# Cross-attention stage: new order of evacuating context projection pieces, probability copies, output turn and LayerNorm work on the tensor, scalar and vector engines

A Trainium2 kernel in raw Bass, reviewed for correctness before it was run.

## The reference

~~~python
import numpy as np
import jax
import jax.numpy as jnp
def _softmax(x, axis=-1):
    return jax.nn.softmax(x, axis=axis)
def _gelu(x):
    return jax.nn.gelu(x, approximate=True)
def _silu(x):
    return jax.nn.silu(x)
def _sigmoid(x):
    return jax.nn.sigmoid(x)
def _layernorm(x, axis=-1, eps=1e-05):
    m = jnp.mean(x, axis=axis, keepdims=True)
    v = jnp.var(x, axis=axis, keepdims=True)
    return (x - m) / jnp.sqrt(v + eps)
def _scatter_add(tgt, idx, src, axis=0):
    return tgt.at[idx].add(src)
def _segment_sum(src, seg, n):
    return jax.ops.segment_sum(src, seg, n)
kernel_name = 'mk_pixart_seq_d1_seqx_r2_af0890'
def setup_inputs(seed: int=0):
    np.random.seed(seed)
    _w = jnp.asarray
    def _rec_inputs():
        import jax
        import jax.numpy as jnp
        _rk = jax.random.key(seed)
        x = -0.0002928 + 1 * jax.random.normal(jax.random.fold_in(_rk, 1), (16, 100, 512), jnp.float32)
        _lenS = 100 - jax.random.randint(jax.random.fold_in(_rk, 7), (16,), 0, max(1, 100 // 4) + 1, jnp.int32)
        _lenS2 = 722 - jax.random.randint(jax.random.fold_in(_rk, 8), (16,), 0, max(1, 722 // 4) + 1, jnp.int32)
        cond_1024 = 0.0061147 + 1.02565 * jax.random.normal(jax.random.fold_in(_rk, 11), (16, 512), jnp.float32)
        _ctx_1024P = jax.random.normal(jax.random.fold_in(_rk, 12), (16, 16, 512), jnp.float32)
        _ctx_1024c = jax.random.dirichlet(jax.random.fold_in(_rk, 512), 0.3 * jnp.ones((16,), jnp.float32), (16, 722))
        _ctx_1024t = jnp.einsum('bsk,bkd->bsd', _ctx_1024c, _ctx_1024P)
        _ctx_1024t = _ctx_1024t * jax.lax.rsqrt(jnp.mean(jnp.square(_ctx_1024t)) + 1e-12) * 0.953939
        ctx_1024 = -0.00265004 + 0.998804 * (_ctx_1024t + 0.3 * jax.random.normal(jax.random.fold_in(_rk, 612), (16, 722, 512), jnp.float32))
        return (x, cond_1024, ctx_1024)
    x, cond_1024, ctx_1024 = _rec_inputs()
    def _L0_xcond_setup():
        import jax, jax.numpy as jnp
        import numpy as np
        LN_EPS = 1e-06
        def _ln(x):
            mu = jnp.mean(x, axis=-1, keepdims=True)
            var = jnp.var(x, axis=-1, keepdims=True)
            return (x - mu) * jax.lax.rsqrt(var + LN_EPS)
        key = jax.random.key(seed)
        H, NH = (512, 16)
        B, N, S = (4, 512, 77)
        MLP = int(H * 4.0)
        ks = jax.random.split(key, 20)
        s = 1.0 / np.sqrt(H)
        return {'x': jax.random.normal(ks[0], (B, N, H), jnp.float32), 'c': jax.random.normal(ks[1], (B, H), jnp.float32), 'context': jax.random.normal(ks[2], (B, S, H), jnp.float32), 'W_mod': jax.random.normal(ks[3], (H, 6 * H), jnp.float32) * s, 'b_mod': jnp.zeros((6 * H,), jnp.float32), 'W_qkv': jax.random.normal(ks[4], (H, 3 * H), jnp.float32) * s, 'b_qkv': jnp.zeros((3 * H,), jnp.float32), 'W_proj': jax.random.normal(ks[5], (H, H), jnp.float32) * s, 'b_proj': jnp.zeros((H,), jnp.float32), 'W_qc': jax.random.normal(ks[6], (H, H), jnp.float32) * s, 'b_qc': jnp.zeros((H,), jnp.float32), 'W_kvc': jax.random.normal(ks[7], (H, 2 * H), jnp.float32) * s, 'b_kvc': jnp.zeros((2 * H,), jnp.float32), 'W_cproj': jax.random.normal(ks[8], (H, H), jnp.float32) * s, 'b_cproj': jnp.zeros((H,), jnp.float32), 'W_mlp1': jax.random.normal(ks[9], (H, MLP), jnp.float32) * s, 'b_mlp1': jnp.zeros((MLP,), jnp.float32), 'W_mlp2': jax.random.normal(ks[10], (MLP, H), jnp.float32) * (1.0 / np.sqrt(MLP)), 'b_mlp2': jnp.zeros((H,), jnp.float32)}
    _L0_xcond_all = _L0_xcond_setup()
    _L0_xcond_in = {k: v for k, v in _L0_xcond_all.items() if k in ('W_mod', 'b_mod', 'W_qkv', 'b_qkv', 'W_proj', 'b_proj', 'W_qc', 'b_qc', 'W_kvc', 'b_kvc', 'W_cproj', 'b_cproj', 'W_mlp1', 'b_mlp1', 'W_mlp2', 'b_mlp2')}
    del _L0_xcond_all
    return {'x': x, 'cond_1024': cond_1024, 'ctx_1024': ctx_1024, 'L0_xcond_W_mod': _L0_xcond_in['W_mod'], 'L0_xcond_b_mod': _L0_xcond_in['b_mod'], 'L0_xcond_W_qkv': _L0_xcond_in['W_qkv'], 'L0_xcond_b_qkv': _L0_xcond_in['b_qkv'], 'L0_xcond_W_proj': _L0_xcond_in['W_proj'], 'L0_xcond_b_proj': _L0_xcond_in['b_proj'], 'L0_xcond_W_qc': _L0_xcond_in['W_qc'], 'L0_xcond_b_qc': _L0_xcond_in['b_qc'], 'L0_xcond_W_kvc': _L0_xcond_in['W_kvc'], 'L0_xcond_b_kvc': _L0_xcond_in['b_kvc'], 'L0_xcond_W_cproj': _L0_xcond_in['W_cproj'], 'L0_xcond_b_cproj': _L0_xcond_in['b_cproj'], 'L0_xcond_W_mlp1': _L0_xcond_in['W_mlp1'], 'L0_xcond_b_mlp1': _L0_xcond_in['b_mlp1'], 'L0_xcond_W_mlp2': _L0_xcond_in['W_mlp2'], 'L0_xcond_b_mlp2': _L0_xcond_in['b_mlp2']}
def reference(x, cond_1024, ctx_1024, L0_xcond_W_mod, L0_xcond_b_mod, L0_xcond_W_qkv, L0_xcond_b_qkv, L0_xcond_W_proj, L0_xcond_b_proj, L0_xcond_W_qc, L0_xcond_b_qc, L0_xcond_W_kvc, L0_xcond_b_kvc, L0_xcond_W_cproj, L0_xcond_b_cproj, L0_xcond_W_mlp1, L0_xcond_b_mlp1, L0_xcond_W_mlp2, L0_xcond_b_mlp2):
    import jax
    import jax.numpy as jnp
    def _L0_xcond_ref(x, c, context, W_mod, b_mod, W_qkv, b_qkv, W_proj, b_proj, W_qc, b_qc, W_kvc, b_kvc, W_cproj, b_cproj, W_mlp1, b_mlp1, W_mlp2, b_mlp2):
        import jax, jax.numpy as jnp
        import numpy as np
        LN_EPS = 1e-06
        def _ln(x):
            mu = jnp.mean(x, axis=-1, keepdims=True)
            var = jnp.var(x, axis=-1, keepdims=True)
            return (x - mu) * jax.lax.rsqrt(var + LN_EPS)
        B, N, H = x.shape
        NH = 16
        hd = H // NH
        scale = hd ** (-0.5)
        c_proj = jax.nn.silu(c) @ W_mod + b_mod
        shift_a, scale_a, gate_a, shift_m, scale_m, gate_m = jnp.split(c_proj, 6, axis=-1)
        def modulate(t, shift, sc):
            return t * (1 + sc[:, None]) + shift[:, None]
        x_norm = modulate(_ln(x), shift_a, scale_a)
        qkv = x_norm @ W_qkv + b_qkv
        q, k, v = jnp.split(qkv, 3, axis=-1)
        q = q.reshape(B, N, NH, hd).transpose(0, 2, 1, 3)
        k = k.reshape(B, N, NH, hd).transpose(0, 2, 1, 3)
        v = v.reshape(B, N, NH, hd).transpose(0, 2, 1, 3)
        attn_w = jax.nn.softmax(jnp.einsum('bhqd,bhkd->bhqk', q, k) * scale, axis=-1)
        attn_out = jnp.einsum('bhqk,bhkd->bhqd', attn_w, v)
        attn_out = attn_out.transpose(0, 2, 1, 3).reshape(B, N, H)
        attn_out = attn_out @ W_proj + b_proj
        x = x + gate_a[:, None] * attn_out
        S = context.shape[1]
        q_c = _ln(x) @ W_qc + b_qc
        kv_c = _ln(context) @ W_kvc + b_kvc
        k_c, v_c = jnp.split(kv_c, 2, axis=-1)
        q_c = q_c.reshape(B, N, NH, hd).transpose(0, 2, 1, 3)
        k_c = k_c.reshape(B, S, NH, hd).transpose(0, 2, 1, 3)
        v_c = v_c.reshape(B, S, NH, hd).transpose(0, 2, 1, 3)
        c_attn_w = jax.nn.softmax(jnp.einsum('bhqd,bhsd->bhqs', q_c, k_c) * scale, axis=-1)
        c_attn_out = jnp.einsum('bhqs,bhsd->bhqd', c_attn_w, v_c)
        c_attn_out = c_attn_out.transpose(0, 2, 1, 3).reshape(B, N, H)
        c_attn_out = c_attn_out @ W_cproj + b_cproj
        x = x + c_attn_out
        x_norm2 = modulate(_ln(x), shift_m, scale_m)
        h = jax.nn.gelu(x_norm2 @ W_mlp1 + b_mlp1)
        h = h @ W_mlp2 + b_mlp2
        x = x + gate_m[:, None] * h
        return x
    x = _L0_xcond_ref(x, cond_1024, ctx_1024, L0_xcond_W_mod, L0_xcond_b_mod, L0_xcond_W_qkv, L0_xcond_b_qkv, L0_xcond_W_proj, L0_xcond_b_proj, L0_xcond_W_qc, L0_xcond_b_qc, L0_xcond_W_kvc, L0_xcond_b_kvc, L0_xcond_W_cproj, L0_xcond_b_cproj, L0_xcond_W_mlp1, L0_xcond_b_mlp1, L0_xcond_W_mlp2, L0_xcond_b_mlp2)
    return x
_drawn_inputs = setup_inputs
def setup_inputs(seed=0):
    import zlib
    import numpy as np
    out = dict(_drawn_inputs(seed))
    spreads = {'L0_xcond_b_mod': (0.0, 0.1),
     'L0_xcond_b_qkv': (0.0, 0.1),
     'L0_xcond_b_proj': (0.0, 0.1),
     'L0_xcond_b_qc': (0.0, 0.572),
     'L0_xcond_b_kvc': (0.0, 0.1),
     'L0_xcond_b_cproj': (0.0, 0.1),
     'L0_xcond_b_mlp1': (0.0, 0.1),
     'L0_xcond_b_mlp2': (0.0, 0.1)}
    factors = {}
    for name, (base, spread) in spreads.items():
        noise = np.random.default_rng([zlib.crc32(name.encode()), seed]).standard_normal(out[name].shape)
        drawn = base * np.exp(spread * noise) if base else spread * noise
        out[name] = jnp.asarray(drawn.astype(out[name].dtype))
    for name, factor in factors.items():
        out[name] = (out[name] * factor).astype(out[name].dtype)
    return out
~~~

## The kernel before

This version passed the check below.

Parts that the change does not touch are left out, as marked.

~~~python
from contextlib import ExitStack
import concourse.bass as bass
from concourse import mybir
F32 = mybir.dt.float32
F32R = mybir.dt.float32r
I32 = mybir.dt.int32
ALU = mybir.AluOpType
ACT = mybir.ActivationFunctionType
AX = mybir.AxisListType
P = 128
B, N, D = 16, 100, 512
S = 722
NH, HD = 16, 32
MLP = 4 * D
FC = D // P
MC = MLP // P
GROUP_BATCHES = 4
GROUPS = B // GROUP_BATCHES
GT = GROUP_BATCHES * N
SCALE = float(HD) ** -0.5
LN_EPS = 1e-6
RSQRT_SEED = 0x5F3759DF
NEWTON_ROUNDS = 3
SEED_STEPS = 3
NEWTON_STEPS = 1 + 4 * NEWTON_ROUNDS
BIAS_OF = {}
# ... lines 27 to 31 left out
BIAS_COLS = _at
# ... lines 33 to 62 left out
class Shared:
    def __init__(self, nc, ctx):
        def sb(name, shape, dt=F32):
            return ctx.enter_context(nc.sbuf_tensor(name, shape, dt))
# ... lines 67 to 74 left out
        self.consts = ctx.enter_context(nc.semaphore("consts"))
        self.kv_landed = [ctx.enter_context(nc.semaphore(f"kv_landed{i}")) for i in range(2)]
# ... lines 77 to 79 left out
def self_attention_stage(nc, sh, dram):
    GJ = GROUP_BATCHES
    UNITS = 2 * GJ
    chunks = [("mod", 0), ("mod", 1), ("qkv", 0), ("qkv", 1), ("qkv", 2), ("mod", 2), ("proj", 0), ("qc", 0)]
    with ExitStack() as ctx:
        def sb(name, shape, dt=F32):
            return ctx.enter_context(nc.sbuf_tensor(name, shape, dt))
        def sem(name):
            return ctx.enter_context(nc.semaphore(name))
        bank = ctx.enter_context(nc.psum_tensor("bank1", [P, 8, 512], F32))
# ... lines 90 to 171 left out
        def _(pe):
# ... lines 173 to 188 left out
            with pe.Fori(0, GROUPS) as g:
# ... lines 190 to 227 left out
                def turn_probs(u):
                    pe.wait_ge(exp_done, UNITS * g + u + 1)
                    if u == 0:
                        pe.wait_ge(xm_ready, GJ * g + GJ)
                    else:
                        pe.wait_ge(p_copied, UNITS * g + u)
                    for h in range(8):
# ... lines 235 to 255 left out
                for u in range(UNITS):
# ... lines 257 to 260 left out
                    turn_probs(u)
                    if u >= 3 and u % 2:
                        turn_att((u - 3) // 2)
                weigh(UNITS - 1)
# ... lines 265 to 279 left out
                for j in range(GJ):
                    pe.wait_ge(ln_b, GJ * g + j + 1)
                    if j < 2:
                        pe.wait_ge(p_copied, UNITS * g + UNITS)
                    else:
                        pe.wait_ge(xn_lo, GJ * g + j - 1)
                    for f in range(FC):
# ... lines 287 to 296 left out
        def _(act):
# ... lines 298 to 306 left out
            with act.Fori(0, GROUPS) as g:
# ... lines 308 to 322 left out
                def copy_probs(u):
                    act.wait_ge(p_turned, UNITS * g + u + 1)
                    act.wait_ge(pv_mm, UNITS * g + (u - 1 if u >= 2 else 0))
                    act.activation(prob_t[u % 2][:], bank[0:N, 4:6, 0:4 * N], ACT.Copy).then_inc(p_copied, 1)
                for u in range(UNITS):
# ... lines 328 to 332 left out
                for f in range(FC):
                    act.wait_ge(proj_mm, FC * g + f + 1)
                    act.wait_ge(x1_ready, FC * g + (f - 1 if f >= 2 else 0))
                    for j in range(GJ):
                        last = act.activation(gated[f % 2][:, j * N:(j + 1) * N], bank[:, f, j * N:(j + 1) * N],
# ... lines 338 to 343 left out
                for f in range(FC):
                    act.wait_ge(q_mm, FC * g + f + 1)
                    act.wait_ge(q_split, 2 * FC * g + (2 * f - 2 if f >= 2 else 0))
                    act.activation(q32[f % 2][:], bank[:, f, 0:GT], ACT.Identity, bias=sh.b_qc_scaled[:, f:f + 1],
                                   scale=SCALE).then_inc(q32_done, 1)
        @block.vector
        def _(dve):
# ... lines 351 to 353 left out
            for k, (kind, q) in enumerate(chunks):
                if kind == "mod":
# ... lines 356 to 359 left out
                    m += 1
                else:
                    dve.wait_ge(w_hi_done, w + 1)
                    sl = slice(q * 512, (q + 1) * 512)
# ... lines 364 to 371 left out
            with dve.Fori(0, GROUPS) as g:
# ... lines 373 to 396 left out
                def soften(u):
# ... lines 398 to 400 left out
                    dve.wait_ge(top_done, UNITS * g + u + 1)
                    dve.wait_ge(p_turned, UNITS * g + (u - 1 if u >= 2 else 0))
                    dve.tensor_tensor(prob[u % 2][:].rearrange("p (b h) k -> p b h k", b=2), s,
                                      top[:, u % 2, :].rearrange("p (b h) -> p b h", b=2).unsqueeze(3).to_broadcast([N, 2, 4, N]),
                                      ALU.subtract).then_inc(sub_done, 1)
                def normalise(u):
                    o = bank[0:N, 6, 0:8 * (HD + 1)].rearrange("p (h d) -> p h d", h=8)
                    heads = att[(u // 2) % 2][:].rearrange("p (f q r d) -> p q r f d", f=4, q=2, r=2)[:, u % 2]
# ... lines 409 to 411 left out
                    dve.wait_ge(recip_done, UNITS * g + u + 1)
                    dve.wait_ge(att_turned, GJ * g + (j - 1 if j >= 2 else 0))
                    dve.tensor_tensor(heads, o[:, :, 0:HD].rearrange("p (r f) d -> p r f d", r=2),
                                      recip[:, u % 2, :].rearrange("p (r f) -> p r f", r=2).unsqueeze(3).to_broadcast([N, 2, 4, HD]),
# ... lines 416 to 427 left out
                for u in range(UNITS):
                    soften(u)
                    if u >= 2:
                        normalise(u - 2)
                    if u >= 4 and u % 2 == 0:
                        split_att((u - 4) // 2)
                normalise(UNITS - 2)
                split_att(GJ - 2)
                normalise(UNITS - 1)
                split_att(GJ - 1)
                for f in range(FC):
# ... lines 439 to 471 left out
            pool.memset(v[:, :, :, HD:HD + 1], 1.0).then_inc(ones_set, 1)
            pool.wait_ge(sh.consts, 48)
            pool.wait_ge(mod_one, 1)
            pool.wait_ge(gate_bias, 2)
            with pool.Fori(0, GROUPS) as g:
                pool.wait_ge(ln_a, GJ * g)
                pool.dma_start(x_tok[:], dram["x_tok"][:, bass.ds(g * GJ, GJ), :]).then_inc(x_landed, 16)
                wait_apart(pool, sh.consts, gated_done, FC * g)
                pool.tensor_copy(gp[:, 0:12, :], sh.mod[:, 0:12, bass.ds(g * GJ, GJ)]).then_inc(gp_ready, 1)
                pool.tensor_copy(gp[:, 12:16, :], sh.gate_bias[:, 0:4, bass.ds(g * GJ, GJ)]).then_inc(gp_ready, 1)
                wait_apart(pool, sh.consts, seed_a, SEED_STEPS * g + SEED_STEPS)
                newton_rsqrt(pool, sh.consts, newton_a, NEWTON_STEPS * g, mean_var[:], var_eps[:], rstd[:], newton_work[:], neg_mean[:])
                wait_apart(pool, sh.consts, seed_b, SEED_STEPS * g + SEED_STEPS)
                newton_rsqrt(pool, sh.consts, newton_b, NEWTON_STEPS * g, mean_var[:], var_eps[:], rstd[:], newton_work[:], neg_mean[:])
def cross_attention_stage(nc, sh, dram):
    TILES = [(t * P, min(P, S - t * P)) for t in range((S + P - 1) // P)]
    CT = len(TILES)
    HALF = S // 2
    WIDE = HALF + 1
    V_UNITS = [(t, c) for t in range(CT) for c in range(FC)]
    V_SLOTS = [4, 5, 6, 7, 12, 13, 14, 15]
    V_SHARE = len(V_UNITS) // len(V_SLOTS)
    SLOTS = {0: ["K2a"], 1: ["K2b"], 2: ["K3a"], 3: ["K3b", "T0"], 8: ["T5", "K0a"], 9: ["K0b"], 10: ["K1a"], 11: ["K1b"]}
    for _i, _s in enumerate(V_SLOTS):
        SLOTS[_s] = [f"T{_s - 3}"] if _s < 8 else []
        SLOTS[_s] += [f"V{t}{c}" for t, c in V_UNITS[_i * V_SHARE:(_i + 1) * V_SHARE]]
    ENDS = {s: [x[:2] if x[0] == "V" else x for x in work if x[0] != "V" or int(x[2]) == FC - 1]
            for s, work in SLOTS.items()}
    ORDER = [x for s in range(NH) for x in ENDS[s]]
    LATE = 4
    SPLIT = [x for x in ORDER if x[0] != "V"]
    VS = [x for x in ORDER if x[0] == "V"]
    BIG = [x for x in ORDER if x[0] != "T"]
    def pieces_done(b, x):
        return len(ORDER) * (b + 1) - LATE + ORDER.index(x) + 1
    def splits_done(b, x):
        return len(SPLIT) * (b + 1) - LATE + SPLIT.index(x) + 1
    def vs_done(b, x):
        return len(VS) * (b + 1) + VS.index(x) + 1
    with ExitStack() as ctx:
        def sb(name, shape, dt=F32):
            return ctx.enter_context(nc.sbuf_tensor(name, shape, dt))
        def sem(name):
            return ctx.enter_context(nc.semaphore(name))
        bank = ctx.enter_context(nc.psum_tensor("bank2", [P, 8, 512], F32))
        PROBS_T, PIECES, OUT, TURNED = 2, 4, 6, 7
        wkv_hi = sb("wkv_hi", [P, FC, 2 * D], F32R)
        wkv_lo = sb("wkv_lo", [P, FC, 2 * D], F32R)
        c_raw = sb("c_raw", [P, CT, D])
        c_norm = sb("c_norm", [P, CT, D])
        c_hi = sb("c_hi", [P, FC, S], F32R)
        c_lo = sb("c_lo", [P, FC, S], F32R)
        stats = sb("stats2", [P, CT, 6])
        mean_var = sb("mean_var2", [P, CT, 2])
        var_eps = sb("var_eps2", [P, CT])
        half_bits = sb("half_bits2", [P, CT], I32)
        rstd = sb("rstd2", [P, CT])
        newton_work = sb("newton_work2", [P, CT])
        neg_mean = sb("neg_mean2", [P, CT])
        k_hi = sb("k_hi", [P, 2, S], F32R)
        k_lo = sb("k_lo", [P, 2, S], F32R)
        k_stack = sb("k_stack", [3 * HD, NH, S + 1], F32R)
        q_stack = sb("q_stack", [3 * HD, NH, N], F32R)
        v_next = sb("v_next", [P, CT, D])
        v_now = sb("v_now", [P, CT, D])
        neg_top = sb("neg_top", [N, NH])
        total = sb("total", [N, NH])
        recip = sb("recip2", [N, NH])
        prob = [sb(f"prob2_{i}", [N, S]) for i in range(2)]
        prob_t = [sb(f"prob_t2_{i}", [P, CT, N]) for i in range(4)]
        out_t = sb("out_t", [P, FC, N])
        att = sb("att2", [N, D])
        w_hi_done, w_lo_done, cleared = sem("w_hi_done2"), sem("w_lo_done2"), sem("cleared")
        ctx_landed = [sem(f"ctx_landed{t}") for t in range(CT)]
        k_landed = [sem(f"k_landed{f}") for f in range(FC)]
        q_landed = [sem(f"q_landed{i}") for i in range(2)]
# ... lines 548 to 550 left out
        piece_mm, hi_done, lo_done, v_copied = (sem(n) for n in ("piece_mm", "hi_done", "lo_done", "v_copied2"))
        v_moved = [sem(f"v_moved{i}") for i in range(2)]
        s_mm, top_done, exp_done, p_turned, p_copied_dve, p_copied_act, pv_mm = (
            sem(n) for n in ("s_mm2", "top_done2", "exp_done2", "p_turned2", "p_copied_dve", "p_copied_act", "pv_mm2"))
        recip_done, out_taken, out_turned, att_ready = (
            sem(n) for n in ("recip_done2", "out_taken", "out_turned", "att_ready2"))
        mod_landed = [sem(f"mod_landed{i}") for i in range(2)]
        mod_mm, mod_added = sem("mod_mm2"), sem("mod_added2")
        def steps(eng, step, modulation=None):
            step(-1)
            if modulation:
                modulation()
            step(0)
            with eng.Fori(1, B - 2) as b:
                step(b)
            step(B - 2, last_ln=True)
            step(B - 1, last_ln=True, last=True)
        def own(b, last, x):
            if x in ORDER[:LATE]:
                return not is_first(b)
            return not last
        def is_first(b):
            return isinstance(b, int) and b < 0
        def is_int(b, n):
            return isinstance(b, int) and b == n
        def piece_bank(x):
            return TURNED if x[0] == "T" else PIECES + BIG.index(x) % 2
        block = ctx.enter_context(nc.Block())
        @block.sync
        def _(sp):
            def load_ctx(m, t):
                at, n = TILES[t]
                sp.dma_start(c_raw[0:n, t, :], dram["ctx"][bass.ds(m, 1), at:at + n, :].rearrange("b s d -> (b s) d")
                             ).then_inc(ctx_landed[t], 16)
            def load_q(b, half):
                hs = slice(8 * half, 8 * half + 8)
                for i, name in enumerate(("q_hi", "q_hi", "q_lo")):
                    sp.dma_start(q_stack[i * HD:(i + 1) * HD, hs, :].bitcast(F32),
                                 dram[name].rearrange("(h d) t -> d h t", d=HD)[:, hs, bass.ds(b * N, N)]
                                 ).then_inc(q_landed[half], 16)
# ... lines 591 to 596 left out
            def step(b, last_ln=False, last=False):
                first = is_first(b)
                if not first:
                    sp.wait_ge(s_mm, NH * b)
                    load_q(b, 1)
                if not last_ln:
                    for t in range(CT):
                        sp.wait_ge(ctx_normed, CT * (b + 2))
                        load_ctx(b + 2, t)
                if not first:
                    wait_apart(sp, sh.consts, lo_done, splits_done(b, "K2b"))
                    if not is_int(b, 0):
                        sp.wait_ge(s_mm, NH * b - 4)
                    stack_k(2)
                    sp.wait_ge(lo_done, splits_done(b, "K3b"))
                    stack_k(3)
                    if not is_int(b, 0):
                        sp.wait_ge(att_ready, b)
                        sp.dma_start(dram["att"][:, bass.ds(b - 1, 1), :].rearrange("p b d -> p (b d)"), att[:]
# ... lines 616 to 623 left out
            def load_modulation():
# ... lines 625 to 627 left out
                sp.dma_start(sh.raw[:, 1], dram["w_cproj"]).then_inc(mod_landed[1], 16)
            for t in range(CT):
                load_ctx(0, t)
            for q in range(2):
                sp.wait_ge(w_lo_done, q + 1)
                sp.dma_start(sh.raw[:, q], dram["w_mod"][:, :, (3 + q) * 512:(4 + q) * 512]).then_inc(mod_landed[q], 16)
            steps(sp, step, load_modulation)
            sp.wait_ge(att_ready, B)
            sp.dma_start(dram["att"][:, B - 1, :], att[:]).then_inc(att_stored, 16)
            sp.wait_ge(att_stored, 16 * B)
            sp.wait_ge(mod_landed[1], 32)
        @block.tensor
        def _(pe):
            pe.wait_ge(w_lo_done, 2)
            pe.wait_ge(cleared, 3)
            def bank_freed(b, x):
                if x[0] == "T":
                    if x != "T0":
                        pe.wait_ge(lo_done, splits_done(b, f"T{int(x[1]) - 1}"))
                    elif not is_first(b) and not is_int(b, 0):
                        pe.wait_ge(att_ready, b)
                    return
                at = BIG.index(x)
                if is_first(b) and at < LATE + 2:
                    return
                before, its_step = BIG[at - 2], (b if at >= 2 else b - 1)
                if before[0] == "V":
                    pe.wait_ge(v_copied, vs_done(its_step, before))
                else:
                    pe.wait_ge(lo_done, splits_done(its_step, before))
            def piece(b, x):
                if x[0] == "T":
                    t = int(x[1])
                    n = TILES[t][1]
                    bank_freed(b, x)
                    pe.wait_ge(ctx_normed, CT * (b + 1) + t + 1)
                    for c in range(FC):
                        mm = pe.transpose(bank[:, TURNED, c * P:c * P + n], c_norm[0:n, t, c * P:(c + 1) * P], sh.ident[0:n, 0:n])
                elif x[0] == "V":
                    t, c = int(x[1]), int(x[2])
                    at_t, n = TILES[t]
                    out = bank[0:n, piece_bank(x[:2]), :]
# ... lines 670 to 675 left out
                    if c < FC - 1:
                        return
                else:
                    f, half = int(x[1]), "ab".index(x[2])
                    at_k = half * (S - WIDE)
                    bank_freed(b, x)
# ... lines 682 to 687 left out
            def scores(b, h):
                if h % 8 == 0:
                    pe.wait_ge(q_landed[h // 8], 48 * (b + 1))
                if h % 4 == 0:
                    pe.wait_ge(k_landed[h // 4], 192 * (b + 1))
                if not (is_int(b, 0) and h == 0):
                    pe.wait_ge(exp_done, NH * b + h)
                for half in range(2):
# ... lines 696 to 698 left out
            def turn_probs(n, h):
                pe.wait_ge(exp_done, n + 1)
                if not is_int(n, 0):
                    pe.wait_ge(p_copied_dve, n)
                    pe.wait_ge(p_copied_act, n)
                for t, (at, rows) in enumerate(TILES):
                    mm = pe.transpose(bank[0:rows, PROBS_T + t // 3, (t % 3) * N:(t % 3 + 1) * N],
                                      prob[h % 2][:, at:at + rows], sh.ident[0:N, 0:N])
                mm.then_inc(p_turned, 1)
            def weigh(b, g):
                pe.wait_ge(p_copied_dve, NH * b + 4 * g + 4)
                pe.wait_ge(p_copied_act, NH * b + 4 * g + 4)
                if g % 2 == 0:
                    pe.wait_ge(v_moved[g // 2], b + 1)
                if g == 0 and not is_int(b, 0):
                    pe.wait_ge(out_taken, b)
                for t, (at, rows) in enumerate(TILES):
                    for j in range(4):
                        h = 4 * g + j
                        mm = pe.matmul(bank[j * HD:(j + 1) * HD, OUT, g * N:(g + 1) * N], v_now[0:rows, t, h * HD:(h + 1) * HD],
                                       prob_t[j][0:rows, t, :], start=(t == 0), stop=(t == CT - 1), tile_position=(0, j * HD))
                mm.then_inc(pv_mm, 1)
            def turn_out(b, t5_step):
                pe.wait_ge(out_taken, b + 1)
                pe.wait_ge(lo_done, splits_done(t5_step, "T5"))
                for f in range(FC):
                    mm = pe.transpose(bank[0:N, TURNED, f * P:(f + 1) * P], out_t[:, f, :], sh.ident)
                mm.then_inc(out_turned, 1)
            def step(b, last_ln=False, last=False):
                for s in range(NH):
                    if not is_first(b):
                        scores(b, s)
                        if s >= 1:
                            turn_probs(NH * b + s - 1, s - 1)
                        elif not is_int(b, 0):
                            turn_probs(NH * b - 1, NH - 1)
                    for x in SLOTS[s]:
                        if own(b, last, x):
                            piece(b, x)
                    if is_first(b):
                        continue
                    if s % 4 == 0 and s > 0:
                        weigh(b, s // 4 - 1)
                    elif s == 0 and not is_int(b, 0):
                        weigh(b - 1, 3)
                    if s == 2 and not is_int(b, 0):
                        turn_out(b - 1, b - 1)
            def modulation():
                for m in range(3):
                    pe.wait_ge(mod_landed[m % 2], 16 * (m // 2 + 1))
                    if m == 2:
                        pe.wait_ge(mod_added, 1)
                    for f in range(4):
                        for c in range(FC):
                            mm = pe.matmul(bank[:, OUT + m % 2, f * B:(f + 1) * B], sh.raw[:, m % 2, c, f * P:(f + 1) * P],
                                           sh.silu[:, c, :], start=(c == 0), stop=(c == FC - 1))
                    mm.then_inc(mod_mm, 1)
                pe.wait_ge(mod_added, 3)
            steps(pe, step, modulation)
            turn_probs(NH * B - 1, NH - 1)
            weigh(B - 1, 3)
            turn_out(B - 1, B - 2)
        @block.scalar
        def _(act):
            for q in range(2):
                act.wait_ge(sh.kv_landed[q], 16)
                act.activation(wkv_hi[:, :, q * 512:(q + 1) * 512], sh.raw[:, q], ACT.Copy).then_inc(w_hi_done, 1)
            def take(b, x):
                src = bank[:, piece_bank(x), :]
                act.wait_ge(piece_mm, pieces_done(b, x))
                if x[0] == "T":
                    at, n = TILES[int(x[1])]
                    act.activation(c_hi[:, :, at:at + n], src.rearrange("p (c s) -> p c s", c=FC)[:, :, 0:n],
                                   ACT.Copy).then_inc(hi_done, 1)
                elif x[0] == "V":
                    n = TILES[int(x[1])][1]
                    if x == "V0":
                        act.wait_ge(v_moved[1], b + 1)
                        act.wait_ge(v_moved[0], b + 1)
                    act.activation(v_next[0:n, int(x[1]), :], src[0:n, :], ACT.Copy).then_inc(v_copied, 1)
                else:
                    f, half = int(x[1]), "ab".index(x[2])
                    if half == 0 and not (is_first(b)) and f < 2:
                        act.wait_ge(k_landed[f + 2], 192 * (b + 1))
                    if half == 0 and f >= 2:
                        act.wait_ge(k_landed[f - 2], 192 * (b + 1))
                    act.activation(k_hi[:, f % 2, half * HALF:(half + 1) * HALF], src[:, half:half + HALF],
                                   ACT.Identity, bias=sh.b("kc", f)).then_inc(hi_done, 1)
            def soften(b, h):
                act.wait_ge(top_done, NH * b + h + 1)
                if not (is_int(b, 0) and h < 2):
                    act.wait_ge(p_turned, NH * b + h - 1)
                if h % 8 == 0 and not is_int(b, 0):
                    act.wait_ge(recip_done, 2 * b - 1 + h // 8)
                act.activation(prob[h % 2][:].rearrange("p (a k) -> p a k", a=2), bank[0:N, 0:2, 1:1 + HALF], ACT.Exp,
                               bias=neg_top[:, h:h + 1], accum_out=total[:, h:h + 1]).then_inc(exp_done, 1)
            def copy_probs(b, h):
                act.wait_ge(p_turned, NH * b + h + 1)
                if not (is_int(b, 0) and h < 4):
                    act.wait_ge(pv_mm, 4 * b + h // 4)
                act.activation(prob_t[h % 4][:, 3:6, :], bank[:, PROBS_T + 1, 0:3 * N].rearrange("p (t q) -> p t q", t=3),
                               ACT.Copy).then_inc(p_copied_act, 1)
            def step(b, last_ln=False, last=False):
                for s in range(NH):
                    if not is_first(b):
                        if s >= 1:
                            copy_probs(b, s - 1)
                        elif not is_int(b, 0):
                            copy_probs(b - 1, NH - 1)
                        soften(b, s)
                    for x in ENDS[s]:
                        if own(b, last, x):
                            take(b, x)
            act.wait_ge(cleared, 3)
            steps(act, step)
            copy_probs(B - 1, NH - 1)
        @block.vector
        def _(dve):
            for q in range(2):
                sl = slice(q * 512, (q + 1) * 512)
                dve.wait_ge(w_hi_done, q + 1)
                dve.tensor_tensor(wkv_lo[:, :, sl], sh.raw[:, q], wkv_hi[:, :, sl].bitcast(F32), ALU.subtract).then_inc(w_lo_done, 1)
            dve.memset(bank[:, PROBS_T + 1, :], 0.0).then_inc(cleared, 1)
            def ln_stats(m, t):
                n = TILES[t][1]
                dve.wait_ge(ctx_landed[t], 16 * (m + 1))
                dve.bn_stats(stats[0:n, t, :], c_raw[0:n, t, :]).then_inc(st_done, 1)
            def ln_seed(m):
                dve.wait_ge(st_done, CT * (m + 1))
                if not is_int(m, 0):
                    wait_apart(dve, sh.consts, ctx_normed, CT * m)
                for t in range(CT):
                    n = TILES[t][1]
                    dve.bn_aggr(mean_var[0:n, t, :], stats[0:n, t, :]).then_inc(mv_done, 1)
                dve.wait_ge(mv_done, CT * (m + 1))
                seed_rsqrt(dve, seed_done, SEED_STEPS * m, mean_var[:], var_eps[:], half_bits[:], rstd[:])
            def take(b, x):
                if x[0] == "V":
                    return
                src = bank[:, piece_bank(x), :]
                dve.wait_ge(hi_done, splits_done(b, x))
                if x[0] == "T":
                    at, n = TILES[int(x[1])]
                    dve.tensor_tensor(c_lo[:, :, at:at + n], src.rearrange("p (c s) -> p c s", c=FC)[:, :, 0:n],
                                      c_hi[:, :, at:at + n].bitcast(F32), ALU.subtract).then_inc(lo_done, 1)
                else:
                    f, half = int(x[1]), "ab".index(x[2])
                    sl = slice(half * HALF, (half + 1) * HALF)
                    dve.scalar_tensor_tensor(out=k_lo[:, f % 2, sl], in0=src[:, half:half + HALF], scalar=sh.b("kc", f),
# ... lines 848 to 852 left out
            def copy_probs(b, h):
                dve.wait_ge(p_turned, NH * b + h + 1)
                if not (is_int(b, 0) and h < 4):
                    dve.wait_ge(pv_mm, 4 * b + h // 4)
                dve.tensor_copy(prob_t[h % 4][:, 0:3, :], bank[:, PROBS_T, 0:3 * N].rearrange("p (t q) -> p t q", t=3)
                                ).then_inc(p_copied_dve, 1)
            def invert_totals(b, half):
                hs = slice(8 * half, 8 * half + 8)
                dve.wait_ge(exp_done, NH * b + 8 * half + 8)
                dve.reciprocal(recip[:, hs], total[:, hs]).then_inc(recip_done, 1)
            def take_out(b):
                dve.wait_ge(pv_mm, 4 * b + 4)
                dve.tensor_copy(out_t[:], bank[:, OUT, 0:FC * N].rearrange("p (f t) -> p f t", f=FC)).then_inc(out_taken, 1)
            def normalise(b):
                dve.wait_ge(out_turned, b + 1)
                dve.wait_ge(recip_done, 2 * b + 2)
                if not is_int(b, 0):
                    dve.wait_ge(att_stored, 16 * b)
                dve.tensor_tensor(att[:].rearrange("p (h d) -> p h d", h=NH),
                                  bank[0:N, TURNED, :].rearrange("p (h d) -> p h d", h=NH),
                                  recip[:].unsqueeze(2).to_broadcast([N, NH, HD]), ALU.mult).then_inc(att_ready, 1)
            def step(b, last_ln=False, last=False):
                for s in range(NH):
                    if not is_first(b):
                        top(b, s)
                        if s >= 1:
                            copy_probs(b, s - 1)
                        elif not is_int(b, 0):
                            copy_probs(b - 1, NH - 1)
                        if s == 1 and not is_int(b, 0):
                            invert_totals(b - 1, 1)
                            take_out(b - 1)
                        if s == 3 and not is_int(b, 0):
                            normalise(b - 1)
                        if s == 9:
                            invert_totals(b, 0)
                    for x in ENDS[s]:
                        if own(b, last, x):
                            take(b, x)
                    if not last_ln:
                        if 6 <= s < 12:
                            ln_stats(b + 2, s - 6)
                        if s == 12:
                            ln_seed(b + 2)
            dve.wait_ge(cleared, 3)
            for t in range(CT):
                ln_stats(0, t)
            ln_seed(0)
            def modulation():
                for m in range(3):
                    dve.wait_ge(mod_mm, m + 1)
                    dve.tensor_tensor(sh.mod[:, 12 + 4 * m:16 + 4 * m, :],
                                      bank[:, OUT + m % 2, 0:4 * B].rearrange("p (f b) -> p f b", f=4),
                                      sh.bias[:, 12 + 4 * m:16 + 4 * m].unsqueeze(2).to_broadcast([P, 4, B]),
                                      ALU.add).then_inc(mod_added, 1)
                dve.wait_ge(mod_added, 3)
                dve.tensor_scalar(sh.mod[:, 16:20, :], sh.mod[:, 16:20, :], 1.0, None, ALU.add)
                dve.tensor_tensor(sh.gate_bias[:, 4:8, :], sh.mod[:, 20:24, :],
                                  sh.bias[:, BIAS_OF["mlp2"]].unsqueeze(2).to_broadcast([P, 4, B]), ALU.mult)
            steps(dve, step, modulation)
            copy_probs(B - 1, NH - 1)
            invert_totals(B - 1, 1)
            take_out(B - 1)
            normalise(B - 1)
        @block.gpsimd
        def _(pool):
            pool.memset(k_stack[:, :, 0:1].bitcast(F32), 0.0)
            pool.memset(mean_var[:, CT - 1, :], 1.0).then_inc(cleared, 1)
            pool.memset(v_next[:, CT - 1, :], 0.0).then_inc(cleared, 1)
            def normalise_ctx(m):
                wait_apart(pool, sh.consts, seed_done, SEED_STEPS * (m + 1))
                newton_rsqrt(pool, sh.consts, newton_done, NEWTON_STEPS * m, mean_var[:], var_eps[:], rstd[:],
                             newton_work[:], neg_mean[:])
                pool.wait_ge(newton_done, NEWTON_STEPS * (m + 1))
                for t, (at, n) in enumerate(TILES):
                    if not is_int(m, 0):
                        wait_apart(pool, sh.consts, piece_mm, pieces_done(m - 2, f"T{t}"))
                    pool.tensor_scalar(c_norm[0:n, t, :], c_raw[0:n, t, :], neg_mean[0:n, t:t + 1], rstd[0:n, t:t + 1],
                                       ALU.add, ALU.mult).then_inc(ctx_normed, 1)
            def move_v(b, half):
                pool.wait_ge(v_copied, CT * (b + 1))
                if not is_int(b, 0):
                    wait_apart(pool, sh.consts, pv_mm, 4 * (b - 1) + 2 * half + 2)
                pool.tensor_copy(v_now[:, :, 256 * half:256 * half + 256], v_next[:, :, 256 * half:256 * half + 256]
                                 ).then_inc(v_moved[half], 1)
            def step(b, last_ln=False, last=False):
                if not is_first(b):
                    move_v(b, 1)
                if not last_ln:
# ... lines 942 to 946 left out
def mlp_stage(nc, sh, dram):
    GJ = GROUP_BATCHES
    HB = 2
    with ExitStack() as ctx:
        def sb(name, shape, dt=F32):
            return ctx.enter_context(nc.sbuf_tensor(name, shape, dt))
        def sem(name):
            return ctx.enter_context(nc.semaphore(name))
        bank = ctx.enter_context(nc.psum_tensor("bank3", [P, 8, 512], F32))
# ... lines 956 to 1075 left out
        def _(act):
# ... lines 1077 to 1092 left out
            with act.Fori(0, GROUPS) as g:
                for c in range(MC):
                    act.wait_ge(h_mm, MC * g + c + 1)
                    if c >= HB:
                        act.wait_ge(h_split, 2 * MC * g + 2 * (c - HB) + 2)
                    elif c == 0:
                        act.wait_ge(h_split, 2 * MC * g)
                    act.activation(xm[:, c % HB, :], bank[:, 4 + c % 4, 0:GT], ACT.Gelu_apprx_tanh,
# ... lines 1101 to 1103 left out
                for f in range(FC):
                    act.wait_ge(y_ready, FC * g + (f - 1 if f >= 2 else 0))
                    for j in range(GJ):
                        last = act.activation(xm[:, 2 + f % 2, j * N:(j + 1) * N], bank[:, f, j * N:(j + 1) * N],
# ... lines 1108 to 1110 left out
        def _(dve):
# ... lines 1112 to 1157 left out
            with dve.Fori(0, GROUPS) as g:
                for c in range(MC):
                    dve.wait_ge(gelu_done, MC * g + c + 1)
                    if c >= HB:
                        dve.wait_ge(y_mm, MC * g + c - HB + 1)
                    elif c == 0:
                        dve.wait_ge(y_mm, MC * g)
                    dve.tensor_copy(h_hi[c % HB][:], xm[:, c % HB, :]).then_inc(h_split, 1)
# ... lines 1166 to 1183 left out
def build(nc, x_tok, x_t, ctx_tok, cond_t, bias_cols, ident, w_mod, w_qkv, w_proj, w_qc, w_kvc, w_cproj, w_mlp1, w_mlp2, out):
# ... lines 1185 to 1187 left out
    dram["x1"] = nc.dram_tensor("scratch_x1", (P, FC, B * N), F32, kind="Internal").ap()
    dram["q_hi"] = nc.dram_tensor("scratch_q_hi", (D, B * N), F32, kind="Internal").ap()
    dram["q_lo"] = nc.dram_tensor("scratch_q_lo", (D, B * N), F32, kind="Internal").ap()
    dram["att"] = nc.dram_tensor("scratch_att", (N, B, D), F32, kind="Internal").ap()
    for name in ("x2", "xm_hi", "xm_lo"):
        dram[name] = nc.dram_tensor("scratch_" + name, (P, FC, B * N), F32, kind="Internal").ap()
# ... lines 1194 to 1198 left out
_INS = ["x_tok", "x_t", "ctx_tok", "cond_t", "bias_cols", "ident", "w_mod", "w_qkv", "w_proj", "w_qc", "w_kvc",
        "w_cproj", "w_mlp1", "w_mlp2"]
def kernel(x, cond_1024, ctx_1024, L0_xcond_W_mod, L0_xcond_b_mod, L0_xcond_W_qkv, L0_xcond_b_qkv,
# ... lines 1202 to 1226 left out
    for name in _INS:
        a = laid[name]
        arrays[f"in_{name}_dram"] = a
        args.append(nc.dram_tensor(f"in_{name}_dram", a.shape, _mybir.dt.from_np(a.dtype), kind="ExternalInput").ap())
    args.append(nc.dram_tensor("out_0_dram", (P, FC, B * N), _mybir.dt.float32, kind="ExternalOutput").ap())
# ... lines 1232 to 1236 left out
~~~

## The change

The change reorders each head slot of the cross-attention pipeline so that the scalar and vector engines do not sit waiting for the piece the tensor engine has only just begun. K and V pieces are evacuated one slot after they are computed, while context transposes are still evacuated in their own slot, ahead of the softmax exponent. `T0` moves ahead of `K3b`, the output turn and normalisation move earlier, and the LayerNorm statistics start one slot later. The `piece_mm`, `hi_done` and `lo_done` targets now come from one function, `done`, which counts the shortened first and last steps explicitly.

~~~diff
--- before.py
+++ after.py
@@ -486,27 +486,35 @@
 def cross_attention_stage(nc, sh, dram):
     TILES = [(t * P, min(P, S - t * P)) for t in range((S + P - 1) // P)]
     CT = len(TILES)
     HALF = S // 2
+    LN_SLOT = 7
     WIDE = HALF + 1
     V_UNITS = [(t, c) for t in range(CT) for c in range(FC)]
     V_SLOTS = [4, 5, 6, 7, 12, 13, 14, 15]
     V_SHARE = len(V_UNITS) // len(V_SLOTS)
-    SLOTS = {0: ["K2a"], 1: ["K2b"], 2: ["K3a"], 3: ["K3b", "T0"], 8: ["T5", "K0a"], 9: ["K0b"], 10: ["K1a"], 11: ["K1b"]}
+    SLOTS = {0: ["K2a"], 1: ["K2b"], 2: ["K3a"], 3: ["T0", "K3b"], 8: ["T5", "K0a"], 9: ["K0b"], 10: ["K1a"], 11: ["K1b"]}
     for _i, _s in enumerate(V_SLOTS):
         SLOTS[_s] = [f"T{_s - 3}"] if _s < 8 else []
         SLOTS[_s] += [f"V{t}{c}" for t, c in V_UNITS[_i * V_SHARE:(_i + 1) * V_SHARE]]
     ENDS = {s: [x[:2] if x[0] == "V" else x for x in work if x[0] != "V" or int(x[2]) == FC - 1]
             for s, work in SLOTS.items()}
     ORDER = [x for s in range(NH) for x in ENDS[s]]
-    LATE = 4
+    OWN = ["K2a", "K2b", "K3a", "K3b"]
     SPLIT = [x for x in ORDER if x[0] != "V"]
     VS = [x for x in ORDER if x[0] == "V"]
     BIG = [x for x in ORDER if x[0] != "T"]
+    def done(seq, b, x):
+        at = seq.index(x)
+        if isinstance(b, int) and b < 0:
+            return len([y for y in seq[:at + 1] if y not in OWN])
+        if isinstance(b, int) and b == B - 1:
+            return len(seq) * B - len(OWN) + len([y for y in seq[:at + 1] if y in OWN])
+        return len(seq) * (b + 1) - len(OWN) + at + 1
     def pieces_done(b, x):
-        return len(ORDER) * (b + 1) - LATE + ORDER.index(x) + 1
+        return done(ORDER, b, x)
     def splits_done(b, x):
-        return len(SPLIT) * (b + 1) - LATE + SPLIT.index(x) + 1
+        return done(SPLIT, b, x)
     def vs_done(b, x):
         return len(VS) * (b + 1) + VS.index(x) + 1
     with ExitStack() as ctx:
         def sb(name, shape, dt=F32):
@@ -565,11 +573,17 @@
                 step(b)
             step(B - 2, last_ln=True)
             step(B - 1, last_ln=True, last=True)
         def own(b, last, x):
-            if x in ORDER[:LATE]:
+            if x in OWN:
                 return not is_first(b)
             return not last
+        def big_before(b, s, last):
+            if s > 0:
+                return [(b, x) for x in ENDS[s - 1] if x[0] != "T" and own(b, last, x)]
+            return [] if is_first(b) else [(b - 1, x) for x in ENDS[NH - 1]]
+        def turned_now(b, s, last):
+            return [x for x in ENDS[s] if x[0] == "T" and own(b, last, x)]
         def is_first(b):
             return isinstance(b, int) and b < 0
         def is_int(b, n):
             return isinstance(b, int) and b == n
@@ -647,9 +661,9 @@
                     elif not is_first(b) and not is_int(b, 0):
                         pe.wait_ge(att_ready, b)
                     return
                 at = BIG.index(x)
-                if is_first(b) and at < LATE + 2:
+                if is_first(b) and at < len(OWN) + 2:
                     return
                 before, its_step = BIG[at - 2], (b if at >= 2 else b - 1)
                 if before[0] == "V":
                     pe.wait_ge(v_copied, vs_done(its_step, before))
@@ -731,8 +745,10 @@
                         if s >= 1:
                             turn_probs(NH * b + s - 1, s - 1)
                         elif not is_int(b, 0):
                             turn_probs(NH * b - 1, NH - 1)
+                        if s == 2 and not is_int(b, 0):
+                            turn_out(b - 1, b - 1)
                     for x in SLOTS[s]:
                         if own(b, last, x):
                             piece(b, x)
                     if is_first(b):
@@ -740,10 +756,8 @@
                     if s % 4 == 0 and s > 0:
                         weigh(b, s // 4 - 1)
                     elif s == 0 and not is_int(b, 0):
                         weigh(b - 1, 3)
-                    if s == 2 and not is_int(b, 0):
-                        turn_out(b - 1, b - 1)
             def modulation():
                 for m in range(3):
                     pe.wait_ge(mod_landed[m % 2], 16 * (m // 2 + 1))
                     if m == 2:
@@ -799,17 +813,19 @@
                 act.activation(prob_t[h % 4][:, 3:6, :], bank[:, PROBS_T + 1, 0:3 * N].rearrange("p (t q) -> p t q", t=3),
                                ACT.Copy).then_inc(p_copied_act, 1)
             def step(b, last_ln=False, last=False):
                 for s in range(NH):
+                    for its_step, x in big_before(b, s, last):
+                        take(its_step, x)
                     if not is_first(b):
                         if s >= 1:
                             copy_probs(b, s - 1)
                         elif not is_int(b, 0):
                             copy_probs(b - 1, NH - 1)
+                    for x in turned_now(b, s, last):
+                        take(b, x)
+                    if not is_first(b):
                         soften(b, s)
-                    for x in ENDS[s]:
-                        if own(b, last, x):
-                            take(b, x)
             act.wait_ge(cleared, 3)
             steps(act, step)
             copy_probs(B - 1, NH - 1)
         @block.vector
@@ -872,28 +888,32 @@
                                   bank[0:N, TURNED, :].rearrange("p (h d) -> p h d", h=NH),
                                   recip[:].unsqueeze(2).to_broadcast([N, NH, HD]), ALU.mult).then_inc(att_ready, 1)
             def step(b, last_ln=False, last=False):
                 for s in range(NH):
+                    again = not is_first(b) and not is_int(b, 0)
                     if not is_first(b):
                         top(b, s)
+                    if s == 1 and again:
+                        take_out(b - 1)
+                    for its_step, x in big_before(b, s, last):
+                        take(its_step, x)
+                    if not is_first(b):
                         if s >= 1:
                             copy_probs(b, s - 1)
-                        elif not is_int(b, 0):
+                        elif again:
                             copy_probs(b - 1, NH - 1)
-                        if s == 1 and not is_int(b, 0):
-                            invert_totals(b - 1, 1)
-                            take_out(b - 1)
-                        if s == 3 and not is_int(b, 0):
-                            normalise(b - 1)
-                        if s == 9:
-                            invert_totals(b, 0)
-                    for x in ENDS[s]:
-                        if own(b, last, x):
-                            take(b, x)
+                    if s == 1 and again:
+                        invert_totals(b - 1, 1)
+                    if s == 2 and again:
+                        normalise(b - 1)
+                    for x in turned_now(b, s, last):
+                        take(b, x)
+                    if s == 9 and not is_first(b):
+                        invert_totals(b, 0)
                     if not last_ln:
-                        if 6 <= s < 12:
-                            ln_stats(b + 2, s - 6)
-                        if s == 12:
+                        if LN_SLOT <= s < LN_SLOT + CT:
+                            ln_stats(b + 2, s - LN_SLOT)
+                        if s == LN_SLOT + CT:
                             ln_seed(b + 2)
             dve.wait_ge(cleared, 3)
             for t in range(CT):
                 ln_stats(0, t)
~~~

## The check

The check is the build for the chip, then a run in the instruction-level simulator with its race detector on. The run must end, and the outputs must be finite and agree with the reference within bounds. The ways it can end:

A. it passes
B. a data race: two accesses to the same memory (SBUF, PSUM or DRAM) that nothing orders, a PSUM bank conflict among them
C. a semaphore race: a wait that different increments can meet, or an increment or clear that is not ordered with a wait and can change what the wait sees
D. deadlock or hang: instructions wait on each other for ever, whether the build finds the cycle, the simulator stops, or the run times out
E. NaN or inf turns up in an output or on the way
F. wrong values: finite, but they differ from the reference by more than the check allows
G. a read of memory that was never written or still holds another tile's data, or an access out of bounds
H. the build refuses the kernel: no space, an operand or instruction that the hardware rules do not allow, or a check of the builder such as low-precision accumulation
I. the chip stops the program with an error

## The review, before the run

**Order of evacuation against order of production.** `piece_mm`, `hi_done` and `lo_done` are plain counters, so the consumers must follow `ORDER`.
- The tensor engine now produces K2a K2b K3a T0 K3b T1 T2 V0 T3 V1 T4 V2 T5 K0a K0b K1a K1b V3 V4 V5, which is 20 pieces.
- The scalar engine takes the previous slot's K/V piece, then this slot's T. That gives K2a in slot 1, K2b in 2, K3a and T0 in 3, K3b and T1 in 4, V0 and T3 in 6, and so on to V4 in 15.
- V5 falls to slot 0 of the next step through `[(b - 1, x) for x in ENDS[NH - 1]]`. The sequence is identical, and `T0` before `K3b` is what makes it so.
- The vector engine follows the same order without V.

**Counts in `done`.**
- Step -1 makes 16 pieces: T0 gives 1, T1 gives 2, V5 gives 16.
- Step b ends at 16 + 20(b+1), which equals the general form at V5, 20(b+1) - 4 + 20.
- Step 15 makes only the four K pieces. K3b gives 320 - 4 + 4 = 320, and the tensor engine's total is 16 + 300 + 4 = 320.
- In `SPLIT` (14 long), K3b of step 15 gives 224. The general form would give 225 and hang, and the `B - 1` branch prevents that.
- The V5 left over from step 14 uses the general form: 316.

**`c_hi` and `c_lo` overwritten early (least trust).** T0's evacuation writes columns 0:128 of the next context while K3b may still be running, because T0's `piece_mm` no longer implies K3b. K3b starts at `at_k = half * (S - WIDE)` = 722 - 362 = 360, so it reads 360:722. K3a reads 0:362 but precedes T0 on the tensor engine. T1 follows K3b. The overlap is disjoint.

**PSUM banks 4 and 5.**
- K2a waits for V4 of the previous step, which the scalar engine takes in slot 15.
- K2b waits for V5, taken first thing in slot 0.
- V5's own start in slot 14 waits for V3, taken at the head of scalar slot 14.
- K3a waits for K2a (vector slot 1), and K3b waits for K2b (vector slot 2). None of these waits needs a later tensor instruction.

**Bank 7 (`TURNED`).** `turn_out(b - 1, b - 1)` waits for `out_taken` and for T5's split. `normalise` waits for `out_turned`, and T0 waits `att_ready >= b`, which now comes in vector slot 2. In step 0, K3a's wait for K2a's split already covers T5, and `mod_added` covers the modulation's use of the bank.

**Bank 6 and `out_t`.** `take_out` in slot 1 waits `pv_mm >= 4b`, met by `weigh(b - 1, 3)` in tensor slot 0. The next `weigh` waits for `out_taken`. The older read of `out_t` is covered by the `out_turned` wait in the previous `normalise`.

**Deadlock.** T(s) now precedes `soften(b, s)` on the scalar engine. The tensor engine's T(s) needs only `exp_done` 16b+s, copies up to 16b+s-1, and T(s-1)'s split, all from slot s-1. Vector slot 2 waits for `turn_out` in tensor slot 2, which needs `take_out` and copies from slot 1. No cycle found.

**V path.** `move_v` waits `v_copied >= 6(b+1)`, now met in slot 0, well before `weigh(b, 0)` in slot 4. V0 waits for both `v_moved` semaphores before overwriting `v_next`.

**`k_hi` reuse.** The `k_landed` waits move with `take` and still precede every overwrite.

**`recip` and `att`.** `invert_totals(b - 1, 1)` in slot 1 precedes `normalise` in slot 2. `normalise` waits for `att_stored` up to 16(b-1), whose DMA was issued in the previous step.

**LayerNorm.** Statistics run in slots 7 to 12 and the seed in 13, inside the 16 slots. The `ctx_normed` guard is unchanged, and `normalise_ctx` uses `pieces_done(m - 2, ...)` with the new indices.

**Numerics.** Arithmetic, shapes and dtypes are unchanged. Some neighbouring lines are not shown, and a leftover use of the removed `LATE` there would stop the build.

Chances: A 90%, B 3%, C 1%, D 3%, E 0.5%, F 1%, G 0.5%, H 0.8%, I 0.2%.

Forecast: A

## The result

The version passed the check.

## An earlier try

An earlier version of this change deadlocked:

~~~text
DeadlockException: Deadlock detected!
simulate(): machine quiescent with 7 timeline(s) still parked — deadlock:
  core 0 I-1847: parked on SemWait { wait: SyncWait { sync_type: semaphore, id: 179, ant_name: Some("lo_done"), wait_mode: sem_ge_imm, wait_value: Some(225), wait_reg: None }, receive_overhead_ns: 0 }
  core 0 I-3912: parked on SemWait { wait: SyncWait { sync_type: semaphore, id: 187, ant_name: Some("p_copied_dve"), wait_mode: sem_ge_imm, wait_value: Some(244), wait_reg: None }, receive_overhead_ns: 12 }
  core 0 I-4774: parked on SemWait { wait: SyncWait { sync_type: semaphore, id: 177, ant_name: Some("piece_mm"), wait_mode: sem_ge_imm, wait_value: Some(321), wait_reg: None }, receive_overhead_ns: 8 }
  core 0 I-4776: parked on DeviceAcquire { device: Engine { engine: Activation, component: WAIT_STAGE }, role: OTHER, parts: DeviceParts { mask: 65535, mode: 0 } }
  core 0 I-5483: parked on SemWait { wait: SyncWait { sync_type: semaphore, id: 178, ant_name: Some("hi_done"), wait_mode: sem_ge_imm, wait_value: Some(225), wait_reg: None }, receive_overhead_ns: 7 }
[cut]
~~~

From that version to this one:

~~~diff
--- before.py
+++ after.py
@@ -501,18 +501,20 @@
     ORDER = [x for s in range(NH) for x in ENDS[s]]
     OWN = ["K2a", "K2b", "K3a", "K3b"]
     SPLIT = [x for x in ORDER if x[0] != "V"]
     VS = [x for x in ORDER if x[0] == "V"]
     BIG = [x for x in ORDER if x[0] != "T"]
     def done(seq, b, x):
         at = seq.index(x)
         if isinstance(b, int) and b < 0:
             return len([y for y in seq[:at + 1] if y not in OWN])
+        if isinstance(b, int) and b == B - 1:
+            return len(seq) * B - len(OWN) + len([y for y in seq[:at + 1] if y in OWN])
         return len(seq) * (b + 1) - len(OWN) + at + 1
     def pieces_done(b, x):
         return done(ORDER, b, x)
     def splits_done(b, x):
         return done(SPLIT, b, x)
     def vs_done(b, x):
         return len(VS) * (b + 1) + VS.index(x) + 1
     with ExitStack() as ctx:
         def sb(name, shape, dt=F32):
~~~

## Why

The risky part of this change is the counting. `piece_mm`, `hi_done` and `lo_done` are plain counters, so a target is exact only if it counts what each step really makes, in the order in which it is made.

**What the earlier try decides.** The two versions differ only by the `if isinstance(b, int) and b == B - 1:` branch in `done`, so the runs isolate it.
- With `T0` ahead of `K3b`, `ORDER.index("K3b")` is 4. The general form at step 15 gives 20·16 − 4 + 5 = 321, because it counts a `T0` that `own` refuses in the last step.
- The tensor engine makes 16 + 15·20 + 4 = 320 pieces. No instruction can make the 321st increment.
- The same sum over `SPLIT`, 14 long, gives 225 against 224 made.

The dump shows exactly these targets: `piece_mm` 321, `hi_done` 225 and `lo_done` 225.

In code order, the scalar engine's slot 4 of step 15 takes K3b first and parks on `piece_mm`. The vector engine's slot 4 takes K3b before `copy_probs(15, 3)` and parks on `hi_done`. The tensor engine's `weigh(15, 0)`, at the end of its slot 4, wants `NH * b + 4 * g + 4` = 244 copies, and the 244th is the copy behind that parked take. The sync engine waits before `stack_k(3)` for `splits_done(b, "K3b")` = 225. The targets are out of reach, so this is no ordinary cycle of waits. The new branch gives 320 and 224, and the run ends.

**The first step.** Step −1 makes no K2 or K3 piece. The `b < 0` branch gives T0 a target of 1. The general form would give 0 at index 3, so the scalar engine could read bank 7 before the transpose (not run). In the old order the four K pieces were a prefix of `ORDER`, and one formula served every step.

**Order of evacuation.** The scalar engine takes the last slot's K and V pieces, then this slot's T; the vector engine does the same without V. In slot 3 that is K3a, T0, and in slot 4 K3b, T1. `3: ["T0", "K3b"]` makes the tensor engine produce in that order. With the old `["K3b", "T0"]`, T0's split would raise `lo_done` to K3b's target, and `stack_k(3)` could start before K3b was split (not run).

**`c_hi` under K3b.** T0's evacuation writes columns 0:128 and no longer waits for K3b. `at_k = half * (S - WIDE)` starts K3b at column 360, so the two are disjoint. T1 and later transposes follow K3b on the tensor engine. Had T0 moved ahead of K3a, which starts at column 0, its evacuation could have overwritten columns still being read (not run).

**Bank 7.** `turn_out` waits for `splits_done(t5_step, "T5")`. `normalise(b - 1)` waits for `out_turned`, and T0 waits for `att_ready`. These sit in tensor slot 2, vector slot 2 and tensor slot 3, so the chain runs forward. At step 0 `pe.wait_ge(mod_added, 3)` covers it, since the vector engine's modulation follows all its takes of step −1.

**Left-over V5.** `[(b - 1, x) for x in ENDS[NH - 1]]` takes it in slot 0 of the next step, with targets 16 after step −1 and 316 after step 14. Both `move_v` and K2b need that evacuation and come after it without a cycle.

The evidence does not settle whether every wait is needed, since no run leaves one out. Some matmul and `top` lines are left out above, so K3b's exact read range is inferred from `at_k` and `WIDE`. The pass shows no race in the simulated order.

## On a chip

The pass does not show whether the reordering saves time on a chip, nor whether the simulator checks PSUM conflicts as the hardware raises them. The Trainium skill's page "PSUM — Partial Sum Buffer" says that two engines touching one bank and 32-partition quadrant at once is an error, reads against reads included; the semaphores printed order the accesses to banks 4, 5, 6 and 7 that were traced. Nothing shown covers a run on a chip.

## The review in hindsight

The forecast was right, and the deciding step was the count in `done`: "The general form would give 225 and hang, and the `B - 1` branch prevents that." The earlier try hung with exactly that target on `hi_done` and `lo_done`, and with 321 on `piece_mm`. The disjoint columns 0:128 and 360:722 were also worked out with numbers.

One flaw is real but small. The deadlock paragraph says that "T(s) needs only `exp_done` 16b+s, copies up to 16b+s-1, and T(s-1)'s split". That leaves out the `ctx_normed` wait that each transpose makes itself, and others ahead of it in the tensor engine's queue. T2 in slot 5 stands behind `weigh(b, 0)`, which needs `v_moved[0]`. T1 stands behind `scores(b, 4)`, which needs `k_landed[1]`, and T5 behind `scores(b, 8)`, which needs `k_landed[2]` and `q_landed[1]`. The V path paragraph closes the first. The tensor engine's `ctx_normed`, `k_landed` and `q_landed` waits were not traced, though the run shows that they are met.

## What to carry to other kernels

When pieces counted by one semaphore change order, recompute every target for the first and last steps that make only part of the list. A formula that treats the missing pieces as a prefix breaks once another piece moves in among them. Compare the largest target of each counter with the total number of increments: here 321 against 320 and 225 against 224 was the whole hang. In a deadlock dump, look first for a target that no instruction can reach before looking for a cycle.
